# A change to a kernel

A Trainium2 kernel in raw Bass. Each change is traced through the code before it is run; then its result is given, and at the end why.

## The inputs

From the reference program:

~~~python
kernel_name = 'mk_hybrid_d1_jaxref_r8_73b810'
~~~

The reference program's inputs, by name, type and shape:

~~~text
L0_attn_a_x: float32 [8, 512, 128]
L0_attn_a_in_proj_w: float32 [4, 384, 128]
L0_attn_a_in_proj_b: float32 [4, 384]
L0_attn_a_out_proj_w: float32 [4, 128, 128]
L0_attn_a_out_proj_b: float32 [4, 128]
L0_attn_a_ffn1_w: float32 [4, 512, 128]
L0_attn_a_ffn1_b: float32 [4, 512]
L0_attn_a_ffn2_w: float32 [4, 128, 512]
L0_attn_a_ffn2_b: float32 [4, 128]
L0_attn_a_ln1_w: float32 [4, 128]
L0_attn_a_ln1_b: float32 [4, 128]
L0_attn_a_ln2_w: float32 [4, 128]
L0_attn_a_ln2_b: float32 [4, 128]
L0_attn_a_final_w: float32 [128]
L0_attn_a_final_b: float32 [128]
L0_attn_b_W_q: float32 [128, 128]
L0_attn_b_W_k: float32 [128, 128]
L0_attn_b_W_v: float32 [128, 128]
L0_attn_b_W_o: float32 [128, 128]
L0_ffn_centroids: float32 [8, 128]
L0_ffn_Wp: float32 [128, 128]
L0_ffn_bp: float32 [128]
L0_ffn_W1: float32 [8, 128, 512]
L0_ffn_b1: float32 [8, 512]
L0_ffn_W2: float32 [8, 512, 128]
L0_ffn_b2: float32 [8, 128]
~~~

## The kernel

This version passes the check below. Parts that the changes do not touch are left out, as marked.

~~~python
import math
from contextlib import ExitStack
import numpy as np
import concourse.bass as bass
from concourse import mybir
F32 = mybir.dt.float32
BF16 = mybir.dt.bfloat16
ALU = mybir.AluOpType
ACT = mybir.ActivationFunctionType
AX = mybir.AxisListType
P = 128
D = 128
T = 512
TT = T // P
JOBS = 8
H, HD = 16, 8
LAYERS = 4
FT = 4
E = 8
EPS = 1e-5
NEG = -3.0e38
SHIFT = 24.0
N_CONST = 22
ONES_PAIR = float(np.array([0x3F803F80], np.uint32).view(np.float32)[0])
NPART = 3
ROW_ALIBI = NPART * NPART * HD
N_ALIBI = 12
ROW_MAX = 96
ROWS = ROW_MAX + NPART
LOADS = 2 * NPART
PAIRS = H // 2
QUADS = H // 4
CPP = 5
CHUNKS = PAIRS * CPP
CPQ = 2 * CPP
HCOLS = 1536
PCOLS = 1280
SKEW = 2 * CPP
AP_QKV, AP_BV, AP_COL, AP_N = 0, 384, 512, 516
FP_W1, FP_W2, FP_B2, FP_WO, FP_BO, FP_COL, FP_N = 0, 512, 1024, 1152, 1280, 1408, 1414
BP_N = 6 * D
MP_C, MP_WP, MP_BP, MP_B1, MP_N = 0, 8, 136, 137, 137 + 32
STREAMS = (6, 2)
GROUPS = len(STREAMS)
TILE = 256
CAPS = tuple(n * T for n in STREAMS)
GTILES = tuple((2 * n + E * (TILE - 1)) // TILE for n in CAPS)
GROWS = tuple(E * n + (k - 2 * n // TILE) * TILE for n, k in zip(CAPS, GTILES))
GBASE = (0, GROWS[0])
ETILES = sum(GTILES)
WN = 2 * FT * P + FT + D
DEEP = 6
CLEAR = N_ALIBI * H * T // D
CLEARS = -(-sum(GROWS) // CLEAR)
TAIL_LEAD, TAIL_RATE = 4, 1.5
HEAD_LAG, HEAD_RATE = 8, 3.3
def _plain(eng):
    eng.get_value_cache().nocache = True
def hybrid_kernel(nc, x, apack, fpack, final, bpack, mpack, b2e, w1e, w2e,
                  alibi, rope, out, part_scr):
    ctx = ExitStack()
    with ctx:
        def sb(name, shape, dt=F32):
            return ctx.enter_context(nc.sbuf_tensor(name, shape, dt))
        def sem(name):
            return ctx.enter_context(nc.semaphore(name))
        xs = sb("xs", [P, JOBS * TT, D])
        ident = sb("ident", [P, P])
        ident_b = sb("ident_b", [P, P], BF16)
        mask_a = sb("mask_a", [P, P], BF16)
        mask_b = sb("mask_b", [P, P], BF16)
        half = sb("half", [P, TT])
        mhalf = sb("mhalf", [P, TT])
        ones = sb("ones", [P, 1])
        ap_sb = sb("ap_sb", [P, AP_N])
        fp_sb = sb("fp_sb", [P, FP_N])
        fin_sb = sb("fin_sb", [P, 2 * D])
        bp_sb = sb("bp_sb", [P, BP_N])
        mp_sb = sb("mp_sb", [P, MP_B1])
        bqs = sb("bqs", [P, 1])
        mshift = sb("mshift", [P, 1])
        stats = sb("stats", [P, TT, 6])
        mv = sb("mv", [P, TT, 2])
        veps = sb("veps", [P, TT])
        rstd = sb("rstd", [P, TT])
        xn = sb("xn", [P, TT, D])
        xnT = sb("xnT", [P, T])
        xnT2 = sb("xnT2", [P, T])
        qk = sb("qk", [P, 2, T])
        resid = sb("resid", [P, 2, T])
        rtmp = sb("rtmp", [P, 2, T])
        parts = sb("parts", [P, 2, NPART, T], BF16)
        QS = [sb(f"QS{i}", [P, H, T], BF16) for i in range(2)]
        KS = [sb(f"KS{i}", [P, H, T], BF16) for i in range(2)]
        V = [sb(f"V{i}", [P, TT, H, HD + 1]) for i in range(4)]
        big = sb("big", [P, 12288])
        Pq = [big[:, n * 4 * HCOLS:(n + 1) * 4 * HCOLS].rearrange("p (h c) -> p h c", h=4) for n in range(2)]
        WX = WN + 2 * D
        pack = [big[:, WX * n:WX * n + WN] for n in range(DEEP)]
        W1 = [pack[n][:, 0:FT * P] for n in range(DEEP)]
        W2 = [pack[n][:, FT * P:2 * FT * P].rearrange("p (f d) -> p f d", f=FT) for n in range(DEEP)]
        B1 = [pack[n][:, 2 * FT * P:2 * FT * P + FT] for n in range(DEEP)]
        B2 = [pack[n][:, WN - D:WN] for n in range(DEEP)]
        xrows = [big[:, WX * n + WN:WX * (n + 1)].rearrange("p (h d) -> p h d", h=2) for n in range(DEEP)]
        rest = big[:, WX * DEEP:]
        yrows = [rest[:, 2 * D * n:2 * D * (n + 1)].rearrange("p (h d) -> p h d", h=2) for n in range(3)]
        xcols = [rest[:, 768 + TILE * n:768 + TILE * (n + 1)] for n in range(2)]
        hT = [rest[:, 1280 + FT * TILE * n:1280 + FT * TILE * (n + 1)].rearrange("p (f t) -> p f t", f=FT) for n in range(2)]
        fhT = sb("fhT", [P, FT, T])
        ones_square = fhT[:, 0, 0:P]
        rope_sb = fhT
        mx = sb("mx", [P, H, 10])
        mneg = sb("mneg", [P, TT, H])
        mres = sb("mres", [P, TT, H])
        mparts = sb("mparts", [P, TT, P], BF16)
        mT = sb("mT", [NPART * H, T], BF16)
        spare = sb("spare", [P, 4])
        OT = sb("OT", [P, QUADS, T])
        rl = sb("rl", [P, H])
        attn = sb("attn", [P, TT, D])
        attnT = sb("attnT", [P, T])
        xload = rtmp[:, 0, :].rearrange("p (t d) -> p t d", t=TT)
        xpT, sqT = xnT2[:], (rtmp[:, 1, :], ap_sb[:, 0:T])
        cproj = sb("cproj", [P, E])
        cn = sb("cn", [P, 3, E])
        R = sb("R", [P, TT, E + 1])
        s4 = sb("s4", [P, 12, TT])
        s8 = sb("s8", [P, 10, TT, E])
        xnR = sb("xnR", [P, 2, TT, D])
        rstats = sb("rstats", [P, TT, 6])
        rmv = sb("rmv", [P, TT, 2])
        rveps = sb("rveps", [P, TT])
        rrstd = sb("rrstd", [P, TT])
        ones_b = sb("ones_b", [P, P], BF16)
        lower_b = sb("lower_b", [P, P], BF16)
        iota_e = sb("iota_e", [P, TT, E])
        row0 = sb("row0", [P, GROUPS, TT, E])
        iota_m = sb("iota_m", [P, E, CAPS[0] // TILE])
        iota_t = sb("iota_t", [P, GTILES[0]])
        before = sb("before", [P, E + 1, E])
        sel_b = sb("sel_b", [P, TT, E], BF16)
        selsum = sb("selsum", [P, E])
        selsum_b = sb("selsum_b", [P, 2, E], BF16)
        wts = sb("wts", [P, JOBS, 2, TT])
        slotf = sb("slotf", [P, 2, TT])
        chosen = sb("chosen", [P, 4, TT, E])
        picks = sb("picks", [P, 4, TT])
        slots = sb("slots", [P, JOBS, 2 * TT], mybir.dt.uint32)
        tab = sb("tab", [P, 4, GTILES[0]])
        table = [sb(f"table{n}", [P, 2, GTILES[n]], mybir.dt.int32) for n in range(GROUPS)]
        yg = [fp_sb[:, 0:2 * T].rearrange("p (k d) -> p k d", k=2 * TT), xnR[:].rearrange("p n t d -> p (n t) d")]
        x_rows = nc.dram_tensor("x_rows", [sum(GROWS), D], F32, kind="Internal").ap()
        e_pack = nc.dram_tensor("e_pack", [E, P, WN], F32, kind="Internal").ap()
        y_rows = nc.dram_tensor("y_rows", [sum(GROWS), D], F32, kind="Internal").ap()
        bank = [ctx.enter_context(nc.psum_tensor(f"bank{i}", [P, T], F32)) for i in range(8)]
        bankA, bankB = bank[0:3], bank[3:5]
        bankPV, bankF, bankR = bank[5], bank[6], bank[7]
        mT_ps = bankF[:, 0:T // 2].bitcast(BF16)
        bankY = bank[3]
        bankX, bankH = [bank[0], bank[4]], [bank[1:3], [bankPV, bankR]]
        bankT = [bankF, bankR]
        bankG = [bankF, bankR, bankF, bankR]
        const_done = sem("const_done")
        const_zero = sem("const_zero")
        pv_clear = sem("pv_clear")
        load_const = sem("load_const")
        alibi_loaded = [sem(f"alibi_loaded{n}") for n in range(2)]
        alibi_cleared = sem("alibi_cleared")
        x_loaded = [sem(f"x_loaded{n}") for n in range(2)]
        xr_loaded = sem("xr_loaded")
        rope_loaded = sem("rope_loaded")
        fln_step = sem("fln_step")
        frstd_ready = sem("frstd_ready")
        fxn_ready = sem("fxn_ready")
        fxt_ready = sem("fxt_ready")
        fxnT_ready = sem("fxnT_ready")
        apack_loaded = sem("apack_loaded")
        fpack_loaded = sem("fpack_loaded")
        bqs_ready = sem("bqs_ready")
        ln_step = sem("ln_step")
        rstd_ready = sem("rstd_ready")
        xn_ready = sem("xn_ready")
        xt_ready = sem("xt_ready")
        xnT_ready = sem("xnT_ready")
        fin_step = sem("fin_step")
        proj_ready = sem("proj_ready")
        qk_ready = sem("qk_ready")
        rproj_ready = sem("rproj_ready")
        rproj_used = sem("rproj_used")
        v_ready = sem("v_ready")
        p1_ready = sem("p1_ready")
        p2_ready = sem("p2_ready")
        r1_ready = sem("r1_ready")
        p3_ready = sem("p3_ready")
        parts_stored = sem("parts_stored")
        stack_loaded = [sem(f"stack_loaded{g}") for g in range(QUADS)]
        a_ready = sem("a_ready")
        a_used = sem("a_used")
        max_step = sem("max_step")
        mparts_ready = sem("mparts_ready")
        mT_made = sem("mT_made")
        mT_ready = sem("mT_ready")
        m_loaded = sem("m_loaded")
        b_ready = sem("b_ready")
        exp_done = sem("exp_done")
        future_cleared = sem("future_cleared")
        pv_done = sem("pv_done")
        ot_done = sem("ot_done")
        otT_ready = sem("otT_ready")
        norm_step = sem("norm_step")
        norm_done = sem("norm_done")
        attnT_made = sem("attnT_made")
        attnT_ready = sem("attnT_ready")
        o_ready = sem("o_ready")
        x_added = sem("x_added")
        h_ready = sem("h_ready")
        gelu_done = sem("gelu_done")
        y_ready = sem("y_ready")
        f_added = sem("f_added")
        table_ready = sem("table_ready")
        e_packed = sem("e_packed")
        w_loaded = [sem(f"w_loaded{n}") for n in range(DEEP)]
        ex_ready = sem("ex_ready")
        exT_ready = sem("exT_ready")
        eh_ready = sem("eh_ready")
        egelu_done = sem("egelu_done")
        ey_ready = sem("ey_ready")
        ey_added = sem("ey_added")
        y_stored = [sem(f"y_stored{n}") for n in range(3)]
        y_gathered = [sem(f"y_gathered{n}") for n in range(2)]
        combine_step = sem("combine_step")
        combined = sem("combined")
        rln_step = sem("rln_step")
        rrstd_ready = sem("rrstd_ready")
        rfin_step = sem("rfin_step")
        rxn_ready = sem("rxn_ready")
        rxt_made = sem("rxt_made")
        rxnT_ready = sem("rxnT_ready")
        sel_ready = sem("sel_ready")
        rank_made = sem("rank_made")
        slot_step = sem("slot_step")
        slots_ready = sem("slots_ready")
        x_scattered = [sem(f"x_scattered{n}") for n in range(2)]
        x_cleared = sem("x_cleared")
        table_step = sem("table_step")
        c_made = sem("c_made")
        c_step = sem("c_step")
        cproj_step = sem("cproj_step")
        cproj_pow = sem("cproj_pow")
        cproj_ready = sem("cproj_ready")
        xp_ready = sem("xp_ready")
        xpT_ready = sem("xpT_ready")
        r_ready = sem("r_ready")
        pick_step = sem("pick_step")
        sum_step = sem("sum_step")
        weight_step = sem("weight_step")
# ... lines 257 to 261 left out
            def __init__(self, eng, s, n, each, k=0):
                self.eng, self.s, self.base, self.each, self.k = eng, s, n * each, each, k
            def link(self, ins, wait=True):
                ins.then_inc(self.s, 1)
                self.k += 1
                assert self.k <= self.each
                if wait:
                    self.eng.wait_ge(self.s, self.base + self.k)
            def end(self):
                assert self.k == self.each, (self.k, self.each)
        def tiles(buf, J):
            if isinstance(J, int):
                return buf[:, J * TT:(J + 1) * TT, :]
            return buf[:, bass.ds(J * TT, TT), :]
        def tile1(buf, J, t):
            if isinstance(J, int):
                return buf[:, J * TT + t, :]
            return buf[:, bass.ds(J * TT + t, 1), :].rearrange("p a d -> p (a d)")
        A_CHUNKS = [[(0, 0, 3)], [(0, 0, 2), (0, 384, 0)], [(1, 0, 3)], [(1, 0, 2), (1, 384, 0)],
                    [(0, 0, 1), (1, 256, 1)]]
        B_CHUNKS = [[(0, 0, 0)], [(0, 0, 1), (0, 384, 3)], [(1, 0, 0)], [(1, 0, 1), (1, 384, 3)],
                    [(0, 0, 2), (1, 256, 2)]]
        KT_COL = [0, 512, 1024, 896]
        def position(b, i, pos, jobs, job_a, job_b, extras):
            ja, ca = divmod((i + 1) * CHUNKS + pos + SKEW, CHUNKS)
            for what, rel, at in extras:
                if at == (pos, 0) and 0 <= i + rel < jobs:
                    what(b, i + rel)
            if 0 <= ja < jobs and job_a:
                job_a(b, ja, ca)
            if 0 <= i < jobs and job_b:
                job_b(b, i, pos)
            for what, rel, at in extras:
                if at == (pos, 1) and 0 <= i + rel < jobs:
                    what(b, i + rel)
        def order(encoder, rope, tile, finish):
            for n in range(-2 * CHUNKS, ENC * CHUNKS):
                encoder(n // CHUNKS, n % CHUNKS)
            tiles_order(0, lambda n: encoder(ENC + n // CHUNKS, n % CHUNKS), tile, finish,
                        lambda n: rope(-2 + n // CHUNKS, n % CHUNKS))
            for n in range(JOBS * CHUNKS):
                rope(n // CHUNKS, n % CHUNKS)
            tiles_order(1, lambda n: rope(JOBS + n // CHUNKS, n % CHUNKS), tile, finish, None)
        def tiles_order(round_, tail, tile, finish, head):
            p = 0
            for h in range(2 * GTILES[0]):
                while p < min(2 * CHUNKS, TAIL_LEAD + TAIL_RATE * h):
                    tail(p)
                    p += 1
                tile(round_, h // 2, h % 2)
            n = 0
            for q in range(2 * GTILES[1]):
                while head and n < HEAD_RATE * (q - HEAD_LAG):
                    head(n)
                    n += 1
# ... lines 317 to 323 left out
        ROPE_EACH = 4
        ENC = LAYERS * JOBS
        CLEARED = ENC - JOBS + 2
        def ln_init(j):
            return [0, 2, 4, 5, 7, 8, 10, 11][j]
        def ln_index(b, j):
            if isinstance(b, int):
                if b == ENC:
                    return LN_B + j
                if j < 4:
                    return [1, 3, 6, 9][j]
            return b + j + JOBS
        LN_B = JOBS + ENC
        XT_B = ENC
        def slot_loads(round_, k):
            return round_ * len(range(k, ETILES, DEEP))
        def first_of_group(S):
            return S % JOBS in (0, STREAMS[0])
        def last_of_group(S):
            return S % JOBS in (STREAMS[0] - 1, JOBS - 1)
        def group(S):
            return GROUPS * (S // JOBS) + (S % JOBS >= STREAMS[0])
        ROUTE = ENC - JOBS
        COMBINE_FROM, COMBINE_EVERY, COMBINE_BESIDE = (7, 4), (6, 5), (1, STREAMS[0])
        COMBINE = {1: (-2, 27), 2: (-1, 8), 3: (-1, 28), 4: (0, 28), 5: (1, 28), 6: (2, 28), 7: (3, 28)}
        GATHER = {1: (-2, 15), 2: (-2, 36), 3: (-1, 16), 4: (0, 20), 5: (1, 20), 6: (2, 20), 7: (3, 20)}
        def gather_buffer(S):
            return 0 if 4 <= S < JOBS else S % 2
        def gathers(S):
            return sum(gather_buffer(n) == gather_buffer(S) for n in range(S + 1))
        def beside(i):
            return i >= GTILES[0]
# ... lines 356 to 358 left out
            def transposes(rows_ready, n, made):
                pe.wait_ge(rows_ready, n + 1)
                for t in range(TT):
                    last = nc.tensor.transpose(bankF[:, t * P:(t + 1) * P], xn[:, t, :], ident[:])
                last.then_inc(made, 1)
            def route_transposes(S):
                pe.wait_ge(rxn_ready, S + 1)
                if S < JOBS:
                    i = ROUTE + S + 2
                    pe.wait_ge(v_ready, min(i + 3, ENC))
                    pe.wait_ge(mT_ready, min(i + 1, ENC))
                    pe.wait_ge(gelu_done, FT * (i - 1))
                for t in range(TT):
                    last = nc.tensor.transpose(bankT[S // JOBS][:, t * P:(t + 1) * P], xnR[:, S % 2, t, :], ident[:])
                last.then_inc(rxt_made, 1)
            def route_project(S):
                pe.wait_ge(rxnT_ready, S + 1)
                mm(bankT[S // JOBS][:], mp_sb[:, MP_WP:MP_WP + D], xnT2[:], start=True, stop=True).then_inc(xp_ready, 1)
            def route_dots(S):
                pe.wait_ge(cproj_ready, 1)
                pe.wait_ge(xpT_ready, 2 * (S + 1))
                bk, sq = bankT[S // JOBS], sqT[S // JOBS]
                for t in range(TT):
                    mm(bk[:, t * 16:t * 16 + E], xpT[:, t * P:(t + 1) * P], cproj[:], start=True, stop=True)
                    last = mm(bk[:, t * 16 + E:t * 16 + E + 1], sq[:, t * P:(t + 1) * P], ones[:, 0:1],
                              start=True, stop=True)
                last.then_inc(r_ready, 1)
# ... lines 386 to 406 left out
                def xt(b, j):
                    if j == 0 and rope_job:
                        pe.wait_ge(slots_ready, JOBS)
                    if j >= 2:
                        pe.wait_ge(mT_ready, b + j - 1)
                    elif j == 1:
                        pe.wait_ge(v_ready, b + 1)
                    transposes(xn_ready, ln_index(b, j), xt_ready)
                def project(b, j, k):
                    if k == 0:
                        pe.wait_ge(xnT_ready, b + j + 1)
                        if j % 4 == 0:
                            pe.wait_ge(apack_loaded, 4 * (b + j) + 16)
                    else:
                        pe.wait_ge(qk_ready, 2 * (b + j) + 1)
                    mm(bankF[:], ap_sb[:, k * D:(k + 1) * D], xnT[:], start=True, stop=True).then_inc(proj_ready, 1)
                def project_rope(b, j, k):
                    if k == 0:
                        pe.wait_ge(xnT_ready, XT_B + j + 1)
                    else:
                        pe.wait_ge(rproj_used, ROPE_EACH * j + k)
                    mm(bankF[:], bp_sb[:, k * D:(k + 1) * D], xnT[:], start=True, stop=True).then_inc(rproj_ready, 1)
                def project_v(b, j):
                    if rope_job:
                        pe.wait_ge(rproj_used, ROPE_EACH * (j + 1))
                        wv = bp_sb[:, 4 * D:5 * D]
                    else:
                        pe.wait_ge(qk_ready, 2 * (b + j) + 2)
                        wv = ap_sb[:, 2 * D:3 * D]
                    for t in range(TT):
                        last = mm(bankF[:, t * D:(t + 1) * D], xnT[:, t * P:(t + 1) * P], wv, start=True, stop=True)
                    last.then_inc(proj_ready, 1)
# ... lines 439 to 506 left out
                def attn_transposes(b, j):
                    pe.wait_ge(norm_done, TT * (b + j + 1))
                    for t in range(TT):
                        last = nc.tensor.transpose(bankR[:, t * P:(t + 1) * P], attn[:, t, :], ident[:])
                    last.then_inc(attnT_made, 1)
                def out_project(b, j):
                    pe.wait_ge(attnT_ready, b + j + 1)
                    if not rope_job and j % 4 == 0:
                        pe.wait_ge(fpack_loaded, 4 * (b + j) + 16)
                    wo = bp_sb[:, 5 * D:6 * D] if rope_job else fp_sb[:, FP_WO:FP_WO + D]
                    for t in range(TT):
                        last = mm(bankR[:, t * D:(t + 1) * D], attnT[:, t * P:(t + 1) * P], wo, start=True, stop=True)
                    last.then_inc(o_ready, 1)
                def max_transposes(b, j):
                    pe.wait_ge(mparts_ready, b + j + 1)
                    if j >= 2 and not rope_job:
                        pe.wait_ge(gelu_done, FT * (b + j - 1))
                    else:
                        pe.wait_ge(v_ready, b + min(j + 1, jobs - 1) + 1)
                    for t in range(TT):
                        last = nc.tensor.transpose(mT_ps[:, t * P:(t + 1) * P],
                                                   mparts[:, t, :], ident_b[:])
                    last.then_inc(mT_made, 1)
                def ffn_xt(b, j):
                    if j > ROUTE:
                        pe.wait_ge(route_step, 18 * (j - ROUTE - 1) + 1)
                    transposes(fxn_ready, b + j, fxt_ready)
                def ffn_up(b, j, ft):
                    if ft == 0:
                        pe.wait_ge(fxnT_ready, b + j + 1)
                    if ft >= 2:
                        pe.wait_ge(gelu_done, FT * (b + j) + ft - 1)
                    mm(bankG[ft][:], fp_sb[:, FP_W1 + ft * P:FP_W1 + (ft + 1) * P], xnT[:],
                       start=True, stop=True).then_inc(h_ready, 1)
# ... lines 541 to 584 left out
            def rows_to_columns(round_, i):
                n = round_ * ETILES + i
                pe.wait_ge(w_loaded[i % DEEP], 2 * 16 * (slot_loads(round_, i % DEEP) + i // DEEP + 1))
                if i == 0:
                    jobs = ENC + round_ * JOBS
                    pe.wait_ge(a_used, CHUNKS * jobs)
                    pe.wait_ge(exp_done, CHUNKS * jobs)
                if n >= 1:
                    pe.wait_ge(exT_ready, n)
                for h in range(2):
                    last = nc.tensor.transpose(bankX[beside(i)][:, h * P:(h + 1) * P], xrows[i % DEEP][:, h, :], ident[:])
                last.then_inc(ex_ready, 1)
# ... lines 597 to 610 left out
            def down(round_, i):
                n = round_ * ETILES + i
                pe.wait_ge(egelu_done, FT * (n + 1))
                if n >= 1:
                    pe.wait_ge(ey_added, n)
                for h in range(2):
                    for ft in range(FT):
                        last = mm(bankY[:, h * D:(h + 1) * D], hT[n % 2][:, ft, h * P:(h + 1) * P],
                                  W2[i % DEEP][:, ft, :], start=(ft == 0), stop=(ft == FT - 1))
                last.then_inc(ey_ready, 1)
            def tile(round_, i, half_tile):
                if half_tile == 0:
                    if i == 0:
                        rows_to_columns(round_, 0)
                    up(round_, i)
                    if i + 1 < ETILES:
                        rows_to_columns(round_, i + 1)
                else:
                    if i >= 1:
                        down(round_, i - 1)
                    if i == ETILES - 1:
                        down(round_, i)
# ... lines 633 to 639 left out
        def _(act):
            A = nc.scalar.activation
            def route_columns(S):
                act.wait_ge(rxt_made, S + 1)
                A(xnT2[:], bankT[S // JOBS][:], ACT.Copy).then_inc(rxnT_ready, 1)
            def route_squares(S):
                act.wait_ge(xp_ready, S + 1)
                bk = bankT[S // JOBS]
                A(xpT, bk[:], ACT.Identity, bias=mp_sb[:, MP_BP:MP_BP + 1]).then_inc(xpT_ready, 1)
                A(sqT[S // JOBS], bk[:], ACT.Square, bias=mp_sb[:, MP_BP:MP_BP + 1]).then_inc(xpT_ready, 1)
            def attention(base, jobs, rope_job):
                def xnt(b, j):
                    act.wait_ge(xt_ready, (XT_B + j if rope_job else b + j) + 1)
                    if not rope_job and j % 4 == 0:
                        act.wait_ge(apack_loaded, 4 * (b + j) + 16)
                    if rope_job:
                        A(xnT[:], bankF[:], ACT.Copy).then_inc(xnT_ready, 1)
                    else:
                        A(xnT[:], bankF[:], ACT.Identity, bias=ap_sb[:, AP_COL + 1:AP_COL + 2],
                          scale=ap_sb[:, AP_COL:AP_COL + 1]).then_inc(xnT_ready, 1)
                def evac_qk(b, j, k):
                    if k == 0 and j % 4 == 0:
                        A(bqs[:], ap_sb[:, AP_COL + 2:AP_COL + 3], ACT.Copy, scale=1.0 / math.sqrt(HD)).then_inc(bqs_ready, 4)
                        act.wait_ge(bqs_ready, b + j + 4)
                    act.wait_ge(proj_ready, 3 * (b + j) + k + 1)
                    if k == 0 and j >= 1:
                        act.wait_ge(p3_ready, 2 * (b + j))
                    if k == 0:
                        A(qk[:, 0, :], bankF[:], ACT.Identity, bias=bqs[:], scale=1.0 / math.sqrt(HD)).then_inc(qk_ready, 1)
                    else:
                        A(qk[:, 1, :], bankF[:], ACT.Identity,
                          bias=ap_sb[:, AP_COL + 3:AP_COL + 4]).then_inc(qk_ready, 1)
# ... lines 672 to 692 left out
                def evac_ot(b, j, g):
                    act.wait_ge(pv_done, QUADS * (b + j) + g + 1)
                    if g == 0 and j > 0:
                        act.wait_ge(otT_ready, TT * (b + j))
                    A(OT[:, g, :], bankPV[:], ACT.Copy).then_inc(ot_done, 1)
                def evac_attn(b, j):
                    act.wait_ge(attnT_made, b + j + 1)
                    A(attnT[:], bankR[:], ACT.Copy).then_inc(attnT_ready, 1)
# ... lines 701 to 707 left out
                def ffn_x(b, j):
                    act.wait_ge(fxt_ready, b + j + 1)
                    A(xnT[:], bankF[:], ACT.Identity, bias=fp_sb[:, FP_COL + 1:FP_COL + 2],
                      scale=fp_sb[:, FP_COL:FP_COL + 1]).then_inc(fxnT_ready, 1)
                def ffn_gelu(b, j):
                    if j >= 1:
                        act.wait_ge(y_ready, b + j)
                    for ft in range(FT):
                        act.wait_ge(h_ready, FT * (b + j) + ft + 1)
                        A(fhT[:, ft, :], bankG[ft][:], ACT.Gelu,
                          bias=fp_sb[:, FP_COL + 2 + ft:FP_COL + 3 + ft]).then_inc(gelu_done, 1)
# ... lines 719 to 730 left out
            def columns(round_, i):
                n = round_ * ETILES + i
                if i == 0:
                    act.wait_ge(pv_done, QUADS * (ENC + round_ * JOBS))
                act.wait_ge(ex_ready, n + 1)
                A(xcols[n % 2], bankX[beside(i)][:, 0:TILE], ACT.Copy).then_inc(exT_ready, 1)
# ... lines 737 to 753 left out
        def _(dve):
            v = nc.vector
            def ln_stats(n, J, steps=ln_step):
                ch = Chain(dve, steps, n, 3)
                for t in range(TT):
                    last = v.bn_stats(stats[:, t, :], tile1(xs, J, t))
                ch.link(last)
                v.tensor_copy(spare[:, 0:1], half[:, 0:1])
                for t in range(TT):
                    last = v.bn_aggr(mv[:, t, :], stats[:, t, :])
                ch.link(last)
                ch.link(v.tensor_scalar(veps[:], mv[:, :, 1], EPS, None, ALU.add), wait=False)
                ch.end()
            def ln_apply(n, J, power=rstd_ready, done=xn_ready, in_place=False):
                dve.wait_ge(power, n + 1)
                for t in range(TT):
                    row = tile1(xs, J, t)
                    last = v.tensor_scalar(row if in_place else xn[:, t, :], row, mv[:, t, 0:1], rstd[:, t:t + 1],
                                           ALU.subtract, ALU.mult)
                last.then_inc(done, 1)
            def route_stats(n, M):
                ch = Chain(dve, rln_step, n, 3)
                for t in range(TT):
                    last = v.bn_stats(rstats[:, t, :], xs[:, M * TT + t, :])
                ch.link(last)
                for t in range(TT):
                    last = v.bn_aggr(rmv[:, t, :], rstats[:, t, :])
                ch.link(last)
                ch.link(v.tensor_scalar(rveps[:], rmv[:, :, 1], EPS, None, ALU.add), wait=False)
                ch.end()
            def final_apply(M):
                dve.wait_ge(rrstd_ready, 2 * M + 1)
                for t in range(TT):
                    row = xs[:, M * TT + t, :]
                    last = v.tensor_scalar(row, row, rmv[:, t, 0:1], rrstd[:, t:t + 1], ALU.subtract, ALU.mult)
                last.then_inc(rfin_step, 1)
            def expert_apply(S, n):
                M = S % JOBS
                dve.wait_ge(rrstd_ready, n + 1)
                if S >= 2:
                    dve.wait_ge(x_scattered[S % 2], 16 * 2 * TT * (S // 2))
                if S >= JOBS and M < 2:
                    dve.wait_ge(combined, 4)
                for t in range(TT):
                    last = v.tensor_scalar(xnR[:, S % 2, t, :], xs[:, M * TT + t, :], rmv[:, t, 0:1], rrstd[:, t:t + 1],
                                           ALU.subtract, ALU.mult)
                last.then_inc(rxn_ready, 1)
            n2, nrm, sc, xn2, omx, mn, t1_, t2_, ra, rb, i1, i2 = (s4[:, i, :] for i in range(12))
            dot, t1, a, ap1, ss, am1, oh1, oh2, den, pick = (s8[:, i, :, :] for i in range(10))
            def b8(x):
                return x.unsqueeze(2).broadcast_to([P, TT, E])
            def row8(x):
                return x.unsqueeze(1).broadcast_to([P, TT, E])
            def distances(S):
                ch = Chain(dve, route_step, S, 18)
                dve.wait_ge(r_ready, S + 1)
                bk = bankT[S // JOBS]
                ch.link(v.tensor_copy(R[:], bk[:, 0:64].rearrange("p (t c) -> p t c", t=TT)[:, :, 0:E + 1]))
                ch.link(v.tensor_copy(n2, R[:, :, E]), wait=False)
# ... lines 813 to 838 left out
            def first_least(ch, x, least, index, one_hot):
                ch.link(v.tensor_reduce(least, x, axis=AX.X, op=ALU.min))
                ch.link(v.tensor_tensor(pick, x, b8(least), ALU.is_equal))
                ch.link(v.tensor_tensor(pick, pick, iota_e[:], ALU.mult))
                ch.link(v.tensor_reduce(index, pick, axis=AX.X, op=ALU.min))
                ch.link(v.tensor_tensor(one_hot, iota_e[:], b8(index), ALU.is_equal))
            def nearest(S):
                ch = Chain(dve, pick_step, S, 15)
                first_least(ch, a, mn, i1, oh1)
                ch.link(v.scalar_tensor_tensor(out=ap1, in0=oh1, scalar=3.0e38, in1=a, op0=ALU.mult, op1=ALU.add))
            def nearest_2(S):
# ... lines 850 to 857 left out
                else:
                    v.tensor_reduce(t1[:, 0, :], sums, axis=AX.X, op=ALU.add).then_inc(sum_step, 1)
                    dve.wait_ge(sum_step, S - S // JOBS * GROUPS - (S % JOBS > STREAMS[0]))
                    ch.link(v.tensor_tensor(selsum[:], selsum[:], t1[:, 0, :], ALU.add))
                v.tensor_copy(selsum_b[:, S % 2, :], selsum[:]).then_inc(sel_ready, 1)
            def picked(S):
                ch = Chain(dve, pick_step, S, 15, 13)
                both = s8[:, 6:8, :, :]
                v.tensor_tensor(chosen[:, 0:2, :, :], both, a.unsqueeze(1).broadcast_to([P, 2, TT, E]), ALU.mult)
                ch.link(v.tensor_tensor(chosen[:, 2:4, :, :], both, ss.unsqueeze(1).broadcast_to([P, 2, TT, E]), ALU.mult))
                ch.link(v.tensor_reduce(picks[:], chosen[:], axis=AX.X, op=ALU.add), wait=False)
                ch.end()
            def weights(S):
                ch = Chain(dve, weight_step, S, 5)
                dve.wait_ge(route_pow, 2 * S + 2)
                ch.link(v.tensor_tensor(picks[:, 0:2, :], picks[:, 0:2, :], picks[:, 2:4, :], ALU.add))
                ch.link(v.reciprocal(ra, picks[:, 1, :]))
                ch.link(v.tensor_tensor(ra, picks[:, 0, :], ra, ALU.mult))
                ch.link(v.tensor_scalar(rb, ra, 1.0, None, ALU.add))
                w1, w2 = wts[:, S % JOBS, 0, :], wts[:, S % JOBS, 1, :]
                ch.link(v.reciprocal(w1, rb))
                v.tensor_tensor(w2, ra, w1, ALU.mult)
                ch.end()
# ... lines 881 to 922 left out
            def route_layernorm(S):
                M = S % JOBS
                if S < JOBS:
                    dve.wait_ge(f_added, 2 * (ROUTE + M + 1))
                    route_stats(2 * M, M)
                else:
                    dve.wait_ge(x_added, 2 * (ENC + M + 1))
                    route_stats(2 * JOBS + M, M)
            def second_layernorm(M):
                dve.wait_ge(rfin_step, 4 * (M + 1))
                route_stats(2 * M + 1, M)
            def route_apply(S):
                expert_apply(S, 2 * S + 1 if S < JOBS else JOBS + S)
            def combine(S):
                M = S % JOBS
# ... lines 938 to 948 left out
            def rope_ln():
                dve.wait_ge(combined, 1)
                ln_stats(ln_index(ENC, 0), 0)
                dve.wait_ge(xt_ready, XT_B)
                dve.wait_ge(fxt_ready, ENC)
                ln_apply(ln_index(ENC, 0), 0)
            def first_layernorms():
                dve.wait_ge(x_loaded[0], 16)
                ln_stats(ln_init(0), 0)
                ln_apply(ln_init(0), 0, in_place=True)
                dve.wait_ge(xn_ready, ln_init(0) + 1)
                ln_stats(ln_index(0, 0), 0)
                ln_apply(ln_index(0, 0), 0)
            def attention(base, jobs, rope_job):
                def stream(b, j):
                    if isinstance(b, int):
                        return j % JOBS
                    return (b + j) & (JOBS - 1)
                def lns(b, j):
                    if rope_job:
                        dve.wait_ge(combined, j + 1)
                    ln_stats(ln_index(b, j), stream(b, j))
                def lna(b, j):
                    if j >= 1:
                        dve.wait_ge(xt_ready, (XT_B if rope_job else b) + j)
                    if j >= 4 and not rope_job:
                        dve.wait_ge(fxt_ready, b + j - 3)
                    ln_apply(ln_index(b, j), stream(b, j))
                def first_ln(b, j, n):
                    k = 2 * j + n
                    if isinstance(b, int) and 0 < k < JOBS:
                        dve.wait_ge(x_loaded[1], 16)
                        ln_stats(ln_init(k), k)
                        ln_apply(ln_init(k), k, in_place=True)
                        dve.wait_ge(xn_ready, ln_init(k) + 1)
                def split1(b, j, k):
                    dve.wait_ge(qk_ready, 2 * (b + j) + k + 1)
                    if j >= 1:
                        dve.wait_ge(parts_stored, 32 * (b + j))
                    v.tensor_copy(parts[:, k, 0, :], qk[:, k, :]).then_inc(p1_ready, 1)
                def split2(b, j, k):
                    dve.wait_ge(r1_ready, 2 * (b + j) + k + 1)
                    v.tensor_copy(parts[:, k, 1, :], resid[:, k, :]).then_inc(p2_ready, 1)
# ... lines 992 to 1006 left out
                def take_v(b, j):
                    dve.wait_ge(proj_ready, (3 * ENC + j + 1) if rope_job else 3 * (b + j) + 3)
                    dst = V[j % 4][:, :, :, 0:HD]
                    src = bankF[:].rearrange("p (t h d) -> p t h d", t=TT, h=H)
                    if j >= 4:
                        dve.wait_ge(pv_done, QUADS * (b + j - 3))
                    if rope_job:
                        v.tensor_copy(dst, src).then_inc(v_ready, 1)
                    else:
                        bias = ap_sb[:, AP_BV:AP_BV + D].rearrange("p (h d) -> p h d", h=H)
                        v.tensor_tensor(dst, src, bias.unsqueeze(1).broadcast_to([P, TT, H, HD]),
                                        ALU.add).then_inc(v_ready, 1)
                def maxima(b, j, c):
                    pair, k = divmod(c, CPP)
                    dve.wait_ge(a_ready, CHUNKS * (b + j) + c + 1)
                    bk = bankA[c % 3]
                    if k < 4:
                        h = 2 * pair + k // 2
                        dst = mx[:, h, 4 * (k % 2):4 * (k % 2) + 4]
                        src = bk[:].rearrange("p (n c) -> p n c", n=4)
                    else:
                        dst = mx[:, 2 * pair:2 * pair + 2, 8:10]
                        src = bk[:].rearrange("p (h n c) -> p h n c", h=2, n=2)
                    v.tensor_reduce(dst, src, axis=AX.X, op=ALU.max).then_inc(a_used, 1)
# ... lines 1031 to 1044 left out
                def evac_max(b, j):
                    dve.wait_ge(mT_made, b + j + 1)
                    if j >= 1:
                        dve.wait_ge(m_loaded, 48 * (b + j))
                    v.tensor_copy(mT[:], mT_ps[0:NPART * H, :]).then_inc(mT_ready, 1)
                def normalise(b, j, t):
                    dve.wait_ge(otT_ready, TT * (b + j) + t + 1)
                    heads = bankR[:].rearrange("p (h c) -> p h c", h=H)
                    ch = Chain(dve, norm_step, TT * (b + j) + t, 1)
                    ch.link(v.reciprocal(rl[:], heads[:, :, HD]))
                    ch.end()
                    if t == 0 and j > 0:
                        dve.wait_ge(attnT_made, b + j)
                    v.tensor_tensor(attn[:, t, :].rearrange("p (h d) -> p h d", h=H), heads[:, :, 0:HD],
                                    rl[:].unsqueeze(2).broadcast_to([P, H, HD]), ALU.mult).then_inc(norm_done, 1)
                def add_x(b, j):
                    dve.wait_ge(o_ready, b + j + 1)
                    rows = tiles(xs, stream(b, j))
                    o = bankR[:].rearrange("p (t d) -> p t d", t=TT)
                    v.tensor_tensor(rows, rows, o, ALU.add).then_inc(x_added, 1)
                    dve.wait_ge(x_added, 2 * (b + j) + 1)
                    if rope_job:
                        v.tensor_copy(spare[:, 0:1], half[:, 0:1]).then_inc(x_added, 1)
                    else:
                        bo = fp_sb[:, FP_BO:FP_BO + D].unsqueeze(1).broadcast_to([P, TT, D])
                        v.tensor_tensor(rows, rows, bo, ALU.add).then_inc(x_added, 1)
                def ffn_lns(b, j):
                    dve.wait_ge(x_added, 2 * (b + j + 1))
                    ln_stats(b + j, stream(b, j), fln_step)
                def ffn_lna(b, j):
                    ln_apply(b + j, stream(b, j), frstd_ready, fxn_ready)
                def ffn_add(b, j):
                    dve.wait_ge(y_ready, b + j + 1)
                    rows = tiles(xs, stream(b, j))
                    y = bankR[:].rearrange("p (t d) -> p t d", t=TT)
                    v.tensor_tensor(rows, rows, y, ALU.add).then_inc(f_added, 1)
                    dve.wait_ge(f_added, 2 * (b + j) + 1)
                    b2 = fp_sb[:, FP_B2:FP_B2 + D].unsqueeze(1).broadcast_to([P, TT, D])
                    v.tensor_tensor(rows, rows, b2, ALU.add).then_inc(f_added, 1)
# ... lines 1084 to 1112 left out
            def add_bias(round_, i):
                n = round_ * ETILES + i
                dve.wait_ge(ey_ready, n + 1)
                if n >= 3:
                    dve.wait_ge(y_stored[n % 3], 16 * (n // 3))
                v.tensor_tensor(yrows[n % 3], bankY[:, 0:2 * D].rearrange("p (h d) -> p h d", h=2),
                                B2[i % DEEP].unsqueeze(1).broadcast_to([P, 2, D]), ALU.add).then_inc(ey_added, 1)
            def tile(round_, i, half_tile):
                if half_tile and i >= 1:
                    add_bias(round_, i - 1)
                if half_tile and i == ETILES - 1:
                    add_bias(round_, i)
            def finish(round_, q):
                S, at = divmod(q - COMBINE_FROM[round_], COMBINE_EVERY[round_])
                if at == 0 and 0 <= S < COMBINE_BESIDE[round_]:
                    combine(round_ * JOBS + S)
                    if round_ == 0:
                        rope_ln()
                if round_ == 1 and q == 2 * GTILES[1]:
                    for S in range(JOBS + COMBINE_BESIDE[1], 2 * JOBS):
                        combine(S)
# ... lines 1134 to 1139 left out
            def step(ins):
                n[0] += 1
                ins.then_inc(cproj_step, 1)
                dve.wait_ge(cproj_step, n[0])
# ... lines 1144 to 1164 left out
            def rsqrt(n, steps=ln_step, done=rstd_ready):
                pool.wait_ge(steps, 3 * n + 3)
                g.tensor_tensor(rstd[:], veps[:], mhalf[:], ALU.pow).then_inc(done, 1)
# ... lines 1168 to 1203 left out
            def init_stack(i):
                q4, k4 = (S[i][:].rearrange("p h t -> p (h t)").bitcast(F32) for S in (QS, KS))
                g.memset(q4[64:ROW_MAX, :], 0.0).then_inc(const_zero, 1)
                g.memset(k4[64:ROW_MAX, :], 0.0).then_inc(const_zero, 1)
                pool.wait_ge(const_zero, 8 + 3 * i)
                g.memset(k4[ROW_MAX:ROWS, :], ONES_PAIR).then_inc(const_zero, 1)
                pool.wait_ge(const_zero, 9 + 3 * i)
                for S, rows in ((QS, alibi[0]), (KS, alibi[1])):
                    g.dma_start(S[i][ROW_ALIBI:ROW_ALIBI + N_ALIBI, :, :], rows).then_inc(alibi_loaded[i], 16)
            def first_ln(b, j, n):
                k = 2 * j + n
                if isinstance(b, int) and 0 < k < JOBS:
                    rsqrt(ln_init(k))
            def final_rows(M):
                rows = xs[:, M * TT:(M + 1) * TT, :]
                fw = fin_sb[:, 0:D].unsqueeze(1).broadcast_to([P, TT, D])
                fb = fin_sb[:, D:2 * D].unsqueeze(1).broadcast_to([P, TT, D])
                pool.wait_ge(rfin_step, 4 * M + 1)
                g.tensor_tensor(rows, rows, fw, ALU.mult).then_inc(rfin_step, 1)
                pool.wait_ge(rfin_step, 4 * M + 2)
                g.tensor_tensor(rows, rows, fb, ALU.add).then_inc(rfin_step, 1)
                pool.wait_ge(rfin_step, 4 * M + 3)
                pool.wait_ge(xr_loaded, 16 * (M + 1))
                g.tensor_tensor(rows, rows, xload, ALU.add).then_inc(rfin_step, 1)
            def route_rsqrt(n):
                pool.wait_ge(rln_step, 3 * n + 3)
                g.tensor_tensor(rrstd[:], rveps[:], mhalf[:], ALU.pow).then_inc(rrstd_ready, 1)
            def norm_root(S):
                pool.wait_ge(route_step, 18 * S + 2)
                g.tensor_tensor(s4[:, 1, :], s4[:, 0, :], half[:], ALU.pow).then_inc(route_pow, 1)
            def picked_root(S):
                pool.wait_ge(pick_step, 15 * S + 15)
                g.tensor_tensor(picks[:, 2:4, :], picks[:, 2:4, :],
                                half[:].unsqueeze(1).broadcast_to([P, 2, TT]), ALU.pow).then_inc(route_pow, 1)
            def scatter(S, k):
                if S == 0 and k == 0:
                    pool.wait_ge(x_cleared, 16 * 2 * CLEARS)
                if k == 0:
                    pool.wait_ge(slots_ready, S + 1)
                for c in range(2 * k, 2 * k + 2):
                    g.indirect_dma_start(
                        out=x_rows, out_offset=bass.IndirectOffsetOnAxis(ap=slots[:, S % JOBS, c:c + 1], axis=0),
                        in_=xnR[:, S % 2, c % TT, :], in_offset=None).then_inc(x_scattered[S % 2], 16)
# ... lines 1247 to 1265 left out
                def split(b, j, k):
                    n = 2 * (b + j) + k
                    pool.wait_ge(p1_ready, n + 1)
                    g.tensor_tensor(resid[:, k, :], qk[:, k, :], parts[:, k, 0, :], ALU.subtract).then_inc(r1_ready, 1)
                def split3(b, j, k):
                    n = 2 * (b + j) + k
                    pool.wait_ge(p2_ready, n + 1)
                    g.tensor_tensor(parts[:, k, 2, :], resid[:, k, :], parts[:, k, 1, :],
                                    ALU.subtract).then_inc(p3_ready, 1)
                def clear_future(b, j, pair):
                    pool.wait_ge(exp_done, CHUNKS * (b + j) + CPP * (pair + 1))
                    h0 = 2 * (pair % 2)
                    rows = Pq[(pair // 2) % 2][:, h0:h0 + 2, :]
                    for n, blocks in ((6, rows.rearrange("p h (n c) -> p (h n) c", c=T)[:, :, 0:P]),
                                      (2, rows[:, :, KT_COL[3]:KT_COL[3] + P])):
                        g.affine_select(out=blocks, in_=blocks, compare_op=ALU.is_ge, fill=0.0, base=0,
                                        pattern=[[0, n], [1, P]],
                                        channel_multiplier=-1).then_inc(future_cleared, 1)
# ... lines 1284 to 1290 left out
                def second_stack(b, j):
                    if isinstance(b, int) and b + j == 0:
                        pool.wait_ge(p3_ready, 2)
                        init_stack(1)
# ... lines 1295 to 1311 left out
            def tile(round_, i, half_tile):
                pass
# ... lines 1314 to 1337 left out
        def _(sp):
# ... lines 1339 to 1346 left out
            def attention(base, jobs, rope_job):
                def layer(b, j):
                    return (b + j) // JOBS if isinstance(b, int) else ((b + j) >> 3) & (LAYERS - 1)
                def load_front(b, j):
                    if j % 4 == 0:
                        sp.wait_ge(v_ready, b + j)
                        src = apack[bass.ds(layer(b, j), 1)].rearrange("a p n -> p (a n)")
                        sp.dma_start(ap_sb[:], src).then_inc(apack_loaded, 16)
                def load_rear(b, j):
                    if j % 4 == 0 and j > 0:
                        sp.wait_ge(f_added, 2 * (b + j))
                        src = fpack[bass.ds(layer(b, j), 1)].rearrange("a p n -> p (a n)")
                        sp.dma_start(fp_sb[:], src).then_inc(fpack_loaded, 16)
                def store(b, j):
                    for k in range(2):
                        sp.wait_ge(p3_ready, 2 * (b + j) + k + 1)
                        sp.dma_start(part_scr[j % 2, k].rearrange("a p t -> p a t"),
                                     parts[:, k, :, :]).then_inc(parts_stored, 16)
# ... lines 1365 to 1381 left out
                def load_max(b, j):
                    sp.wait_ge(mT_ready, b + j + 1)
                    for a in range(NPART):
                        sp.dma_start(QS[j % 2][ROW_MAX + a:ROW_MAX + a + 1, :, :],
                                     mT[a * H:(a + 1) * H, :]).then_inc(m_loaded, 16)
# ... lines 1387 to 1389 left out
                def pack_experts(b, j):
                    if j == 1:
                        rows = e_pack.rearrange("e p f -> p e f")
                        for dst, src in ((rows[:, :, 0:FT * P], w1e.rearrange("p (e f) -> p e f", e=E)),
                                         (rows[:, :, FT * P:2 * FT * P], w2e.rearrange("p (e f) -> p e f", e=E)),
                                         (rows[:, :, 2 * FT * P:2 * FT * P + FT],
                                          mpack[:, MP_B1:MP_N].rearrange("p (e f) -> p e f", e=E)),
                                         (rows[:, :, WN - D:WN], b2e.unsqueeze(0).broadcast_to([P, E, D]))):
                            sp.dma_start(dst, src).then_inc(e_packed, 16)
                def residual(b, j):
                    if j >= ROUTE:
                        M = j - ROUTE
                        if M >= 1:
                            sp.wait_ge(rfin_step, 4 * M)
                        sp.dma_start(rtmp[:, 0, :].rearrange("p (t d) -> p t d", t=TT),
                                     xv[:, M * TT:(M + 1) * TT, :]).then_inc(xr_loaded, 16)
                def clear_rows(b, j):
                    for n in range(max(2 * (j - 1), 0), min(2 * j, CLEARS)):
                        r0 = n * CLEAR
                        w = min(CLEAR, sum(GROWS) - r0)
                        for rows in (x_rows, y_rows):
                            sp.dma_start(rows[r0:r0 + w, :].rearrange("(r k) d -> r (k d)", k=T // D),
                                         alibi[2].rearrange("a h t -> (a h) t")[0:w * D // T, :]).then_inc(x_cleared, 16)
# ... lines 1413 to 1416 left out
            def load_tile(round_, i):
# ... lines 1418 to 1421 left out
                if at == 0:
                    sp.wait_ge(table_ready, GROUPS * round_ + g + 1)
                    for n in range(2):
                        sp.wait_ge(x_scattered[n], 16 * TT * (round_ * JOBS + (STREAMS[0], JOBS)[g]))
                if i >= DEEP:
                    sp.wait_ge(ey_added, round_ * ETILES + i - DEEP + 1)
# ... lines 1428 to 1434 left out
            def store_tile(round_, i):
                n = round_ * ETILES + i
                sp.wait_ge(ey_added, n + 1)
                sp.dma_start(y_rows[bass.ds(row_of[i], TILE), :].rearrange("(h p) d -> p h d", p=P),
                             yrows[n % 3]).then_inc(y_stored[n % 3], 16)
            row_of = {}
            def tile(round_, i, half_tile):
                if half_tile == 0:
                    if i == 0:
                        for n in range(DEEP - 1):
                            load_tile(round_, n)
                    if i + DEEP - 1 < ETILES:
                        load_tile(round_, i + DEEP - 1)
                elif i >= 1:
                    store_tile(round_, i - 1)
                if half_tile and i == ETILES - 1:
                    store_tile(round_, i)
            def finish(round_, q):
                if round_ == 0 and q == 0:
                    sp.wait_ge(y_ready, ENC)
                    sp.dma_start(rope_sb[:], rope).then_inc(rope_loaded, 16)
# ... lines 1456 to 1460 left out
def kernel(**inputs):
# ... lines 1462 to 1467 left out
    def rep(v):
        return np.broadcast_to(v[..., None, :], (*v.shape[:-1], P, v.shape[-1]))
# ... lines 1470 to 1489 left out
    def part(v):
        return (v.view(np.uint32) & np.uint32(0xFFFF0000)).view(f)
# ... lines 1492 to 1508 left out
    C, S = cos[dim // 2], sin[dim // 2] * np.where(dim % 2 == 0, -1, 1)[:, None].astype(f)
# ... lines 1510 to 1515 left out
    args = [nc.dram_tensor(k, v.shape, F32, kind="ExternalInput").ap() for k, v in arrays.items()]
    out = nc.dram_tensor("out_x", [JOBS, T, D], F32, kind="ExternalOutput").ap()
    part_scr = nc.dram_tensor("part_scr", [2, 2, NPART, P, T], BF16, kind="Internal").ap()
# ... lines 1519 to 1522 left out
~~~

## The check

Each version is built for the chip and then run in the instruction-level simulator with its race detector on. The run must end, and the outputs must be finite and agree with the reference within bounds. A version can fail by a data race, a semaphore race, a deadlock, NaN or inf, wrong values, a read of memory that it has not written, or a refusal by the build. The simulator fills memory that was never written with NaN and refuses most reads of bytes that still belong to an earlier tile.

## Change 1, to the kernel above

~~~diff
--- before.py
+++ after.py
@@ -40,7 +40,7 @@
 FP_W1, FP_W2, FP_B2, FP_WO, FP_BO, FP_COL, FP_N = 0, 512, 1024, 1152, 1280, 1408, 1414
 BP_N = 6 * D
 MP_C, MP_WP, MP_BP, MP_B1, MP_N = 0, 8, 136, 137, 137 + 32
-STREAMS = (6, 2)
+STREAMS = (4, 4)
 GROUPS = len(STREAMS)
 TILE = 256
 CAPS = tuple(n * T for n in STREAMS)
@@ -53,7 +53,7 @@
 CLEAR = N_ALIBI * H * T // D
 CLEARS = -(-sum(GROWS) // CLEAR)
 TAIL_LEAD, TAIL_RATE = 4, 1.5
-HEAD_LAG, HEAD_RATE = 8, 3.3
+HEAD_LAG, HEAD_RATE = 8, 2.1
 def _plain(eng):
     eng.get_value_cache().nocache = True
 def hybrid_kernel(nc, x, apack, fpack, final, bpack, mpack, b2e, w1e, w2e,
~~~

### Trace

1. Hunk 1 sets `STREAMS` to (4, 4). It moves `CAPS`, `GTILES`, `GROWS`, `GBASE`, `ETILES`, `CLEARS`, `COMBINE_BESIDE`, `first_of_group`, `last_of_group`, `group`, `beside`, the shapes of `iota_m`, `iota_t`, `tab`, `table`, `row0`, and the trip counts of `tiles_order`. Hunk 2 sets `HEAD_RATE` to 2.1, which paces `head(n)` among the group 1 tiles. `TAIL_LEAD, TAIL_RATE = 4, 1.5` stay.

2. Sizes. Before: `CAPS` = (3072, 1024), `GTILES` = (8184//256, 4088//256) = (31, 15), `GROWS` = (26368, 9984). After: `CAPS` = (2048, 2048), `GTILES` = (23, 23), `GROWS` = (18176, 18176). `ETILES` is 46 and the row sum 36352 both times, so `x_rows`, `y_rows` and `CLEARS` = 48 are unchanged. `tab`, `iota_t` and `iota_m` shrink; `table1` gains the 64 bytes that `table0` loses. Space and bounds close here.

3. Do the combines still match the groups? `COMBINE_BESIDE` becomes (1, 4). In round 1, `finish` combines S = 0..3 at q = 4, 9, 14, 19, all in group 0, below the loop's 46; `range(JOBS + COMBINE_BESIDE[1], 2 * JOBS)` takes 12..15 at the end. In round 0 the head holds `COMBINE` entries 1, 2, 3 at n = 27, 48, 68, still group 0; 4 and later come at rel 0 and above, after the tiles. Consistent. The waits inside `gather` are left out.

4. Head pace. `n < HEAD_RATE * (q - HEAD_LAG)`: at q = 45 the bound is 77.7, so 78 positions are issued; before, at q = 29, it was 69.3, so 70. What follows that loop is left out. The head's score chunks start at n = 30 on `bankA`, while tiles with `beside` use `bank[4]`, `bankPV` and `bankR`. No new bank clash appears from this.

5. Tail pace, which the diff leaves alone: `for h in range(2 * GTILES[0])` with `p < min(2 * CHUNKS, TAIL_LEAD + TAIL_RATE * h)`, and `2 * CHUNKS` = 80. Before, h ran to 61 and p reached 80 at h = 51 (80.5). Now h ends at 45, bound 71.5, so only positions 0..71 are issued there. Are 72..79 issued later? The printed part resets nothing for `p` and goes on to `n = 0`; a remainder could only stand in the left-out lines.

6. Does the order matter even if a remainder stands there? SP `tile` issues `load_tile(round_, i + DEEP - 1)` at half 0 with DEEP - 1 = 5. Group 1's first tile was 31, prefetched at i = 26, h = 52, one step after the tail had finished. Now it is tile 23, prefetched at i = 18, h = 36, when the tail stands at 58 positions.

7. That load runs `sp.wait_ge(table_ready, GROUPS * round_ + g + 1)` and `sp.wait_ge(x_scattered[n], 16 * TT * (round_ * JOBS + (STREAMS[0], JOBS)[g]))`: with g = 1 it needs 16 * 4 * 8 = 512 on each semaphore, so every scatter of stream 7. SP stops in program order until then.

8. Who still moves? `store_tile(17)` is at h = 37, behind SP's wait. `add_bias(20)` is issued on DVE at h = 43 and waits `y_stored[20 % 3]` at `16 * (20 // 3)` = 96, whose sixth increment is the store of tile 17. DVE therefore stops at h = 43, having issued tail positions below 68.5, that is 0..68. PE at h = 44 issues `rows_to_columns(0, 23)`, which waits `w_loaded` for the blocked load. So DVE can pass at most position 28 of block ENC + 1.

9. Is stream 7's routing finished by then? `route_transposes` sets `i = ROUTE + S + 2`, which for S = 7 is ENC + 1, and it waits for `gelu_done` of `FT * (i - 1)`. This places the transposes in the second tail block. After them come `route_project`, `route_dots`, the 18-link `distances`, the 15-link picks, ranks, slots, then eight indirect DMAs by `scatter` and the group table. DVE and Pool work is needed well beyond the transposes. The exact positions of these extras are left out, so a finish by position 28 cannot be excluded.

10. A correction to step 5's weight: the missing tail positions are not needed for the fault, since steps 6 to 8 stop SP and then DVE first. If routing has DVE work at position 29 or later, `table_ready` or `x_scattered` waits on DVE, DVE on `y_stored`, and `y_stored` on SP, which waits on them. Positions 32..39, if never issued, would starve the same wait. Round 1 has the same counts with `rope` as the tail.

11. Forecast. The shapes and combine schedule hold. The weighty finding is the unscaled tail: group 1's prefetch moved from h = 52 to h = 36 and the tail no longer reaches 80 in 46 halves. A circular wait among SP, DVE and PE in round 0 is expected, ahead of any wrong value. The unseen positions leave a small chance of passing.

Verdict before the run: it deadlocks (chance of passing: 9 in 100).

### Result

The version deadlocked.

~~~text
DeadlockException: Deadlock detected!
simulate(): machine quiescent with 7 timeline(s) still parked — deadlock:
  Core 0: SP waits for DVE, DVE waits for SP.
  Core 0: SP is stuck at I-38927 (EventSemaphore, just before kernel.py:1430): table_ready (Sem162) is 1 and must be >= 2. DVE I-33767 (TensorScalarPtr, kernel.py:921) would add 1, but comes 968 instructions after I-32137, where DVE is stuck; 1 more instruction would add to it.
  Core 0: DVE is stuck at I-32137 (TensorTensor, kernel.py:1118): y_stored2 (Sem178) is 80 and must be >= 96. SP I-38958 (DMACopy, kernel.py:1438) would add 16, but comes 12 instructions after I-38927, where SP is stuck; 24 more instructions would add to it.
  Core 0: PL is stuck at I-36144 (EventSemaphore, just before kernel.py:1262): y_stored0 (Sem176) is 96 and must be >= 128. SP I-38989 (DMACopy, kernel.py:1438) would add 16, but comes 23 instructions after I-38927, where SP is stuck; 24 more instructions would add to it.
  Core 0: PE is stuck at I-14797 (EventSemaphore, just before kernel.py:595): w_loaded5 (Sem169) is 96 and must be >= 128. SP I-38951 (DMACopy, kernel.py:1432) would add 16, but comes 9 instructions after I-38927, where SP is stuck; 21 more instructions would add to it.
  Core 0: ACT is stuck at I-23934 (Activation, kernel.py:736): ex_ready (Sem170) is 23 and must be >= 24. PE I-14799 (Matmult, kernel.py:595) would add 1, but comes 2 instructions after I-14797, where PE is stuck; 68 more instructions would add to it.
~~~

## Trying a fix

Step 8 found the stop: SP needs `table_ready` 2 and has 1, DVE needs `y_stored2` 96 and has 80, PE waits at `w_loaded5`. Step 5's shortfall likely joins in, since Pool already waits for `y_stored0`. A repair has to end the tail before h = 36; `TAIL_LEAD` 28 ends it at 35.

~~~diff
--- before.py
+++ after.py
@@ -53,5 +53,5 @@
 CLEAR = N_ALIBI * H * T // D
 CLEARS = -(-sum(GROWS) // CLEAR)
-TAIL_LEAD, TAIL_RATE = 4, 1.5
+TAIL_LEAD, TAIL_RATE = 28, 1.5
 HEAD_LAG, HEAD_RATE = 8, 2.1
 def _plain(eng):
~~~

The bound at h = 35 becomes 28 + 52.5 = 80.5, so all 80 positions precede the prefetch of tile 23 at h = 36. Group 1 moved 16 halves earlier, and 24 more positions of lead shift the tail by the same 16, leaving batches and half-tile parity as they were from position 28 on. Positions 4 to 27 now precede tile 0; a left-out extra or wait tied to the old pacing, or a fault in the slower head, remains the risk. Chance of passing: 82 in 100.

The patched version deadlocked.

~~~text
DeadlockException: Deadlock detected!
simulate(): machine quiescent with 35 timeline(s) still parked — deadlock:
  core 0 I-14289: parked on DeviceAcquire { device: Engine { engine: PE, component: WAIT_STAGE }, role: OTHER, parts: DeviceParts { mask: 65535, mode: 0 } }
  core 0 I-14289: parked on SemWait { wait: SyncWait { sync_type: semaphore, id: 171, ant_name: Some("exT_ready"), wait_mode: sem_ge_imm, wait_value: Some(1), wait_reg: None }, receive_overhead_ns: 29 }
  core 0 I-14290: parked on DeviceAcquire { device: Engine { engine: PE, component: WAIT_STAGE }, role: OTHER, parts: DeviceParts { mask: 65535, mode: 0 } }
  core 0 I-14291: parked on DeviceAcquire { device: Engine { engine: PE, component: WAIT_STAGE }, role: OTHER, parts: DeviceParts { mask: 65535, mode: 0 } }
[cut]
~~~

### A second try, on top of the first

The first try's cause stands, but its patch brought a new stop at tile 0. In the message, which is cut, PE I-14289 waits for `exT_ready` 1. That count comes from `columns(round_, 0)` on ACT, behind all ACT work of the lead. With `TAIL_LEAD` 28 the two engines are cut at position 28. An ACT extra before it likely needs PE work placed at or after it, while PE already stands in tile 0; the extras are left out. At 4 the start worked. This repair keeps that start and raises the slope. DVE must issue all 80 positions before `add_bias(20)` at h = 43, PE before tile 23 at h = 44. A `TAIL_RATE` of 2 reaches 4 + 76 = 80 at h = 38, with batches no larger than the two positions of before.

~~~diff
--- before.py
+++ after.py
@@ -53,5 +53,5 @@
 CLEAR = N_ALIBI * H * T // D
 CLEARS = -(-sum(GROWS) // CLEAR)
-TAIL_LEAD, TAIL_RATE = 28, 1.5
+TAIL_LEAD, TAIL_RATE = 4, 2
 HEAD_LAG, HEAD_RATE = 8, 2.1
 def _plain(eng):
~~~

Tile 0 again follows four positions, as in the version that passed. DVE and PE have issued the tail by h = 38, ahead of their stops at 43 and 44, so stream 7 can be routed while SP waits at h = 36. SP then lacks only positions 76 to 79, which are unlikely to feed that routing. Left-out extras at the new batch edges, and the head behind them, remain the risk. Chance of passing: 77 in 100.

The patched version passed the check.

The run bears out the higher slope with the old start; the patched version was not run on a chip. The patch cures the fault and gives up some spreading of the tail over group 0's tiles. The first try's "A repair has to end the tail before h = 36" is too strict: the tail that passed ends at h = 38, while SP waits. "DVE must issue all 80 positions" is too strong: it must issue those that stream 7's routing and group 1's table need. The "ACT extra" before position 28 is a guess at left-out lines.

## Why change 1 failed

The code's rule is that an engine stays at an unmet `wait_ge`, so no ring of such waits may form. In the passing kernel the tail reached 80 at h = 51, before group 1's first load at h = 52.

The message's account of `table_ready` shows a second fault: one increment made and two to come, 3 where the code asks for up to 4. Every paced position has to be issued within its loop unless a remainder follows. The missing one is likely group 1's of round 0, in the positions that rate 1.5 leaves out; the patched rate mends both.

The first patch's run adds a third rule: tile 0 couples PE and ACT at once, so the positions before it have to leave ACT able to reach `columns(round_, 0)`. A lead of 4 does that. The cut message of the first patch shows only PE's wait, so that ACT stopped inside the longer lead is inferred, and the printed lines do not show at which extra.

A chip would hang too: the Trainium skill's hang page names unsatisfiable semaphore waits.

The trace in hindsight. The forecast was right, and steps 6 to 8 decided it. Step 1 is false where it says the hunk "moves" `ETILES`, `CLEARS` and "the shapes of" `row0`: these stay 46, 48 and `[P, GROUPS, TT, E]` with `GROUPS` 2; step 2 corrects the first two. Step 9 left open, on left-out extras, whether routing ends by position 28; the message settles that the next `table_ready` increment comes after DVE's stop. Step 5's doubt about a remainder of positions 72..79 is not settled by the printed lines, but the message's count of 3 increments makes it likely that no remainder is issued. The patched version issues all 80 in the loop, so it lacks that shortfall.

To carry over. When group sizes move the first load that waits on late routing, recompute at which half-tile it is issued and whether the paced tail has issued the routing before an engine needs a store queued behind that load. Mend the pace without moving the point at which the first tile starts, unless the work before it is checked on every engine.
